# A change to a kernel

A Trainium2 kernel in raw Bass. Each change is traced through the code before it is run; then its result is given, and at the end why.

## The inputs

The reference program's inputs, by name, type and shape:

~~~text
x: float32 [32, 128, 256]
ctx_512: float32 [32, 128, 128]
L0_attn_in_proj_w: float32 [1024, 256]
L0_attn_conv_w: float32 [512, 1, 4]
L0_attn_conv_b: float32 [512]
L0_attn_x_proj_w: float32 [32, 512]
L0_attn_dt_proj_w: float32 [512, 16]
L0_attn_dt_proj_b: float32 [512]
L0_attn_D_param: float32 [512]
L0_attn_out_proj_w: float32 [256, 512]
L0_xattn_Wq: float32 [256, 256]
L0_xattn_bq: float32 [256]
L0_xattn_Wk: float32 [128, 256]
L0_xattn_bk: float32 [256]
L0_xattn_Wv: float32 [128, 256]
L0_xattn_bv: float32 [256]
L0_ffn_centroids: float32 [8, 256]
L0_ffn_ln_g: float32 [8, 256]
L0_ffn_ln_b: float32 [8, 256]
L0_ffn_w1: float32 [8, 1024, 256]
L0_ffn_b1: float32 [8, 1024]
L0_ffn_w2: float32 [8, 256, 1024]
L0_ffn_b2: float32 [8, 256]
~~~

## The kernel

This version passes the check below. Parts that the changes do not touch are left out, as marked.

~~~python
from contextlib import ExitStack
import concourse.bass as bass
from concourse import mybir
F32 = mybir.dt.float32
F32R = mybir.dt.float32r
I32 = mybir.dt.int32
ALU = mybir.AluOpType
ACT = mybir.ActivationFunctionType
X = mybir.AxisListType.X
P = 128
EPS = 1e-5
def decoder_program(nc, x, ctx, ctx_t, in_w_t, dt_w_t, dt_b, out_w_t, wq_t, wk_t, wv, bv, lane_w,
                    w1_t, w2_t, b2, out):
    NB, T, D = x.shape
    C = ctx.shape[2]
    DI = out_w_t.shape[0]
    NS = dt_w_t.shape[0]
    E, _, F = w1_t.shape
    assert T == P and C == P and NS <= 31
    KD, KI, KF = D // P, DI // P, F // P
    GB = 4
    G = NB // GB
    GT = GB * T
    TILES = NB
    SLOTS = TILES + E - 1
    RING = 4
    SP_ = 40
    assert SLOTS <= SP_ and G == 8 and E == G and KI == GB and SLOTS % RING == 3
    rows_dram = nc.dram_tensor("token_rows", (NB * T, 2 * D), F32, kind="Internal").ap()
    with ExitStack() as stack:
        def sb(name, cols, dt=F32):
            return stack.enter_context(nc.sbuf_tensor(name, [P, cols], dt))
        def sem(name):
            return stack.enter_context(nc.semaphore(name))
        def split(ap, n):
            return ap.rearrange("p (n w) -> p n w", n=n)
        bank = [stack.enter_context(nc.psum_tensor(f"bank{i}", [P, 512], F32)) for i in range(8)]
# ... lines 38 to 42 left out
        before = sb("before", P)
        small = sb("small", 256)
        cols = [0]
        def piece(n):
            a = cols[0]
            cols[0] += n
            return small[:, a:a + n]
# ... lines 50 to 62 left out
        def take(ap, spots):
            out_, at = {}, 0
            for name, n in spots:
                out_[name] = ap[:, at:at + n]
                at += n
            assert at <= ap.shape[1], (at, ap.shape)
            return out_
        lane_parts = [("conv_w", 4 * KI), ("conv_b", KI), ("d", KI), ("xp", KI * NS), ("bq", KD), ("bk", KD),
                      ("cent", KD * E), ("ln_g", KD * E), ("ln_b", KD * E), ("b1", E * KF)]
        lane_sb = sb("lane_sb", sum(n for _, n in lane_parts))
        L = take(lane_sb[:, :], lane_parts)
        conv_w_sb, conv_b_sb, d_sb, xpw_sb = split(L["conv_w"], KI), L["conv_b"], L["d"], split(L["xp"], KI)
        bq_sb, bk_sb, cent_sb = L["bq"], L["bk"], split(L["cent"], KD)
        WEIGHTS_AT = 98272
        class Placed:
            def __init__(self, at):
                self.at = at
            def __call__(self, name, n, dt=F32):
                t = nc.alloc_sbuf_tensor_at(name, [P, n], dt, offset=self.at)
                self.at += 4 * ((n + 7) // 8 * 8)
                return t[:, :]
        put = Placed(WEIGHTS_AT)
        w1_sb = put("w1_sb", E * KD * F)
        w2_sb = put("w2_sb", E * KF * D)
        weights_end = put.at
        put = Placed(WEIGHTS_AT)
# ... lines 89 to 105 left out
        B = take(arena[:, :], [("row", GB * 2 * D), ("xlT", KD * GT), ("pr", GT), ("xn", GB * D), ("xnT", KD * GT),
# ... lines 107 to 113 left out
        wq_sb, wk_sb, wqk = split(B["gT"], KD), split(B["wk"], KD), split(B["wqk"], KD)
        Dm = take(arena[:, :], [("rows", RING * 2 * D), ("xT", KD * P), ("h", F), ("hT0", F), ("hT1", F),
                                ("o", 2 * D), ("b2", E * D)])
        b2_sb = split(Dm["b2"], E)
        slot_rows = split(Dm["rows"], RING)
        xT_d = split(Dm["xT"], KD)
        hT_d = [split(Dm["hT0"], KF), split(Dm["hT1"], KF)]
        o_d = split(Dm["o"], 2)
        Cm = take(x_flat[:, :], [("lo_hot", TILES * P), ("hi_hot", TILES * SP_), ("hi_val", TILES * 2 * SP_)])
# ... lines 123 to 128 left out
        Im = take(iotas[:, :], [("e8", E), ("k128", TILES), ("lane", P), ("slot", SP_), ("tok", TILES)])
        gather_cols, scatter_cols = sb("gather_cols", RING, I32), sb("scatter_cols", 2, I32)
        gather_col = [gather_cols[:, k:k + 1] for k in range(RING)]
        scatter_col = [scatter_cols[:, k:k + 1] for k in range(2)]
        idx = sb("idx", 4 * TILES + 3 * SP_, I32)
        pos_i, hi_i, lo_i = (idx[:, k * TILES:(k + 1) * TILES] for k in range(3))
        gather_i, scatter_i, expert_i = (idx[:, 4 * TILES + k * SP_:4 * TILES + (k + 1) * SP_] for k in range(3))
        names = """ld_x0 ld_x1 ld_x ld_inw ld_lane ld_dt ld_outw ld_wb ld_ct ld_c ld_w1 ld_w2 ld_b2
# ... lines 137 to 143 left out
            c_step c_ealpha c_prefix c_slots c_map
            d_gather_col d_scatter_col d_xT_done d_xT_ready d_h_done d_h_copied d_hT_done d_hT_act d_hT_dve d_y_done d_yb
            d_o_ready d_scattered_0 d_scattered_1""".split()
        S = {n: sem(n) for n in names}
        lns = [{k: sem(f"ln{i}_{k}") for k in ("stats", "aggr", "eps", "rstd", "out")} for i in range(3)]
        gath = [sem(f"d_gathered_{i}") for i in range(RING)]
        scat = [S[f"d_scattered_{i}"] for i in range(2)]
        def ln_stats(dve, which, g):
            stats, mv, var, _ = ln_tmp[which]
            s = lns[which]
            dve.nop(nofuse=True)
            for j in range(GB):
                nc.vector.bn_stats(stats[:, j, :], x_flat[:, bass.ds(g * (GB * D) + j * D, D)]).then_inc(s["stats"], 1)
            for j in range(GB):
                dve.wait_ge(s["stats"], GB * g + j + 1)
                dve.nop(nofuse=True)
                nc.vector.bn_aggr(mv[:, j, :], stats[:, j, :]).then_inc(s["aggr"], 1)
            dve.wait_ge(s["aggr"], GB * g + GB)
            if which == 2:
                nc.vector.tensor_scalar(var[:, GB:2 * GB], mv[:, :, 1], 1 + EPS, EPS * EPS, ALU.mult, ALU.add)
            nc.vector.tensor_scalar(var[:, 0:GB], mv[:, :, 1], EPS, None, ALU.add).then_inc(s["eps"], 1)
        def ln_rstd(pool, which, g):
            _, _, var, rstd = ln_tmp[which]
            s = lns[which]
            pool.wait_ge(s["eps"], g + 1)
            nc.gpsimd.tensor_tensor(rstd, var, mhalf[:, 0:var.shape[1]], ALU.pow).then_inc(s["rstd"], 1)
        def ln_apply(dve, which, g, rstd, src, dst, done):
            mv = ln_tmp[which][1]
            for j in range(GB):
                nc.vector.tensor_scalar(dst(j), src(j), mv[:, j, 0:1], rstd[:, j:j + 1],
                                        ALU.subtract, ALU.mult).then_inc(done, 1)
        def x_tile(g, j):
            return x_flat[:, bass.ds(g * (GB * D) + j * D, D)]
        PEEL = 4
        LOOP = SLOTS // RING * RING
        block = stack.enter_context(nc.Block())
        @block.sync
        def _(sp_):
# ... lines 182 to 200 left out
            def expert_weights(e):
                sp_.dma_start(split(w1_sb[:, bass.ds(e * (KD * F), KD * F)], KD),
                              w1_t[bass.ds(e, 1)].rearrange("o (k p) f -> p (o k) f", p=P)).then_inc(S["ld_w1"], 16)
                sp_.dma_start(split(w2_sb[:, bass.ds(e * (KF * D), KF * D)], KF),
                              w2_t[bass.ds(e, 1)].rearrange("o (k p) d -> p (o k) d", p=P)).then_inc(S["ld_w2"], 16)
            def next_ct(g):
                sp_.wait_ge(S["b_scores"], g + 1)
                sp_.dma_start(split(cT_sb, GB), ctv[:, bass.ds((g + 1) * GB, GB), :]).then_inc(S["ld_ct"], 16)
            def next_c(g):
                sp_.wait_ge(S["b_g_done"], g + 1)
                sp_.dma_start(c_sb, cv[:, bass.ds((g + 1) * GB, GB), :]).then_inc(S["ld_c"], 16)
            def rows_out(g):
                sp_.wait_ge(S["b_xhat"], GB * g + GB)
                sp_.wait_ge(S["b_base"], GB * g + GB)
                sp_.dma_start(rows_dram.rearrange("(b t) w -> t b w", t=T)[:, bass.ds(g * GB, GB), :],
                              B["row"].rearrange("p (j w) -> p j w", j=GB)).then_inc(S["b_rows_out"], 16)
# ... lines 217 to 231 left out
        def _(pool):
# ... lines 233 to 236 left out
            pool.wait_ge(S["fills_set"], 3)
            nc.gpsimd.affine_select(out=ident[:, :], in_=ones[:, :], compare_op=ALU.is_equal, fill=0.0, base=0,
                                    pattern=[[-1, P]], channel_multiplier=1).then_inc(S["ident_set"], 1)
            nc.gpsimd.affine_select(out=before[:, :], in_=ones[:, :], compare_op=ALU.is_gt, fill=0.0, base=0,
                                    pattern=[[1, P]], channel_multiplier=-1).then_inc(S["ident_set"], 1)
            nc.gpsimd.memset(b_stack[0:NS + 1, :].bitcast(F32), 1.0).then_inc(S["fills_set"], 1)
            pool.wait_ge(S["ident_set"], 2)
            pool.wait_ge(S["fills_set"], 4)
            nc.gpsimd.memset(b_stack[64:64 + NS + 1, :].bitcast(F32), 1.0).then_inc(S["fills_set"], 1)
            pool.wait_ge(S["fills_set"], 5)
            def gated(g, par):
                for c in range(KI):
                    pool.wait_ge(S["a_y"], KI * g + c + 1)
                    nc.gpsimd.tensor_tensor(yv[:, c, :], yv[:, c, :], gz[par][:, c, :], ALU.mult) \
                        .then_inc(S["a_gated"], 1)
            ln_rstd(pool, 0, 0)
            ln_rstd(pool, 0, 1)
            for name, base, step, per_lane in (("e8", -E, 1, 0), ("k128", 0, P, 0), ("lane", 0, 1, 0),
                                               ("slot", 0, 1, 0), ("tok", 1, P, 1)):
                nc.gpsimd.iota(Im[name], pattern=[[step, Im[name].shape[1]]], base=base, channel_multiplier=per_lane,
                               allow_small_or_imprecise_dtypes=True).then_inc(S["consts_set"], 1)
            ln_rstd(pool, 0, 2)
            gated(0, 0)
            with pool.Fori(0, (G - 4) // 2) as it:
                for k in range(2):
                    ln_rstd(pool, 0, 2 * it + k + 3)
                    gated(2 * it + k + 1, (k + 1) % 2)
            ln_rstd(pool, 0, G - 1)
            gated(G - 3, 1)
            gated(G - 2, 0)
            ln_rstd(pool, 1, 0)
            gated(G - 1, 1)
            def add_bv(g):
                pool.wait_ge(lns[1]["out"], GB * g + GB)
                pool.nop(nofuse=True)
                for j in range(GB):
                    nc.gpsimd.tensor_tensor(x_tile(g, j), x_tile(g, j), B["bv"], ALU.add).then_inc(S["b_xbv"], 1)
            def base_rows(g):
                if not isinstance(g, int) or g > 0:
                    pool.wait_ge(S["b_rows_out"], 16 * g)
                for j in range(GB):
                    pool.wait_ge(lns[2]["out"], GB * g + j + 1)
                    pool.nop(nofuse=True)
                    nc.gpsimd.tensor_tensor(row[:, j, 1, :], x_tile(g, j), xlB[:, j, :], ALU.add) \
                        .then_inc(S["b_base"], 1)
            def rstd_b(g):
                pool.wait_ge(lns[1]["out"], GB * g)
                ln_rstd(pool, 1, g)
            rstd_b(1)
            pool.wait_ge(S["ld_wb"], 16 * 4)
            add_bv(0)
            rstd_b(2)
            def step_b(i, has_next, has_stats):
                if has_stats:
                    rstd_b(i + 3)
                if has_next:
                    add_bv(i + 1)
                ln_rstd(pool, 2, i)
                base_rows(i)
            step_b(0, True, True)
            with pool.Fori(1, G - 3) as i:
                step_b(i, True, True)
            step_b(G - 3, True, False)
            step_b(G - 2, True, False)
            step_b(G - 1, False, False)
            def gather(s, k):
                nc.gpsimd.tensor_copy(gather_col[k], gather_i[:, bass.ds(s, 1)]).then_inc(S["d_gather_col"], 1)
                pool.wait_ge(S["d_gather_col"], s + 1)
                pool.nop(nofuse=True)
                nc.gpsimd.indirect_dma_start(
                    out=slot_rows[:, k, :], out_offset=None, in_=rows_dram,
                    in_offset=bass.IndirectOffsetOnAxis(ap=gather_col[k], axis=0)).then_inc(gath[k], 16)
            def scatter(s, k):
                pool.wait_ge(S["d_o_ready"], s + 1)
                pool.nop(nofuse=True)
                nc.gpsimd.tensor_copy(scatter_col[k], scatter_i[:, bass.ds(s, 1)]).then_inc(S["d_scatter_col"], 1)
                pool.wait_ge(S["d_scatter_col"], s + 1)
                pool.nop(nofuse=True)
                nc.gpsimd.indirect_dma_start(
                    out=out.rearrange("b t d -> (b t) d"), in_=o_d[:, k, :], in_offset=None,
                    out_offset=bass.IndirectOffsetOnAxis(ap=scatter_col[k], axis=0),
                    bounds_check=NB * T - 1, oob_is_err=False).then_inc(scat[k], 16)
            pool.wait_ge(S["b_rows_out"], 16 * G)
            pool.wait_ge(S["b_stage_copied"], G + 3)
            pool.wait_ge(S["c_map"], 1)
            for s in range(RING):
                gather(s, s)
            pool.wait_ge(S["c_map"], 2)
            def serve(s, k, more=True):
                scatter(s, k % 2)
                if more:
                    gather(s + RING, k)
            with pool.Fori(0, LOOP // RING - 1) as it:
                for k in range(RING):
                    serve(RING * it + k, k)
            for s in range(LOOP - RING, SLOTS):
                serve(s, s % RING, s + RING < SLOTS)
            pool.wait_ge(scat[0], 16 * ((SLOTS + 1) // 2))
            pool.wait_ge(scat[1], 16 * (SLOTS // 2))
        @block.tensor
        def _(pe):
            matmul = nc.tensor.matmul
            def transpose_xn(g):
                pe.wait_ge(lns[0]["out"], GB * g + GB)
                for k in range(KD):
                    if not isinstance(g, int) or g > 0:
                        pe.wait_ge(S["a_gz"], KI * (g - 1) + k + 1)
                    for j in range(GB):
                        mm = nc.tensor.transpose(bank[k][:, j * P:(j + 1) * P], xnA[:, j, k * P:(k + 1) * P], ident[:, :])
                    mm.then_inc(S["a_transposed"], 1)
            def in_proj(g, c, first_col, to, done):
                lhs = [w[:, k, first_col + c * P:first_col + (c + 1) * P] for w in (inw_hi, inw_lo) for k in range(KD)]
                for k in range(2 * KD):
                    pe.wait_ge(S["a_xnT_hi"], KD * g + k % KD + 1)
                    matmul(to, lhs[k], xnT_hi[:, k % KD, :], start=(k == 0), stop=False)
                for k in range(KD):
                    pe.wait_ge(S["a_xnT_lo"], KD * g + k + 1)
                    mm = matmul(to, lhs[k], xnT_lo[:, k, :], start=False, stop=(k == KD - 1))
                mm.then_inc(done, 1)
            def x_part(g):
                for c in range(KI):
                    if not isinstance(g, int) or g > 0:
                        pe.wait_ge(S["a_abs"], GB * (g - 1) + c + 1)
                    in_proj(g, c, 0, bank[2 + c][:, :], S["a_x_done"])
            def z_part(g, resid_before=True):
                for c in range(KI):
                    if c >= 2:
                        pe.wait_ge(S["a_taps"], 3 * KI * g + 2 * KI + c - 1)
                    elif resid_before:
                        pe.wait_ge(S["a_resid"], 2 * (g - 2) + c + 1)
                    in_proj(g, c, DI, bank[c][:, :], S["a_z_done"])
            def x_proj(g, par):
                for c in range(KI):
                    pe.wait_ge(S["a_xs"], KI * g + c + 1)
                    mm = matmul(bank[6][0:NS, :], xpw_sb[:, c, :], xs[par][:, c, :], start=(c == 0), stop=(c == KI - 1))
                mm.then_inc(S["a_xp_done"], 1)
            def dt_proj(g):
                pe.wait_ge(S["a_b_hi"], 2 * g + 2)
                pe.wait_ge(S["a_b_lo"], g + 1)
                for j in range(GB):
                    if j < 2:
                        pe.wait_ge(S["a_gz"], KI * g + j + 3)
                    tokens = b_stack[:, j * P:(j + 1) * P]
                    matmul(bank[2 + j][:, :], tokens, dtw_stack[:, 0:DI], start=True, stop=True).then_inc(S["a_dt_done"], 1)
                for j in range(GB):
                    mm = matmul(bank[6][:, 2 * j:2 * j + 2], b_stack[:, j * P:(j + 1) * P], dtw_stack[:, DI:DI + 2],
                                start=True, stop=True)
                mm.then_inc(S["a_dt_done"], 1)
            def alpha_rows(g):
                for j in range(GB):
                    pe.wait_ge(S["a_diag"], GB * g + j + 1)
                    mm = matmul(bank[7][:, j * P:(j + 1) * P], ones[:, :], diag[:, j * P:(j + 1) * P],
                                start=True, stop=True)
                mm.then_inc(S["a_alpha_rows"], 1)
            def out_proj(g):
                pe.wait_ge(S["a_gated"], KI * g + KI)
                for j in range(GB):
                    for c in range(KI):
                        mm = matmul(bank[j // 2][:, (j % 2) * D:(j % 2) * D + D],
                                    yv[:, c, j * P:(j + 1) * P], outw_sb[:, c, :], start=(c == 0), stop=(c == KI - 1))
                    mm.then_inc(S["a_out_done"], 1)
            def step_a(g, par, has_prev=True, has_next=True):
                x_proj(g, par)
                if has_next:
                    transpose_xn(g + 1)
                dt_proj(g)
                if has_next:
                    x_part(g + 1)
                if has_prev:
                    out_proj(g - 1)
                alpha_rows(g)
                if has_next:
                    z_part(g + 1, has_prev)
# ... lines 410 to 441 left out
            def transpose_b(src, done):
                for k in range(KD):
                    for j in range(GB):
                        mm = nc.tensor.transpose(bank[k][:, j * P:(j + 1) * P], src[:, j, k * P:(k + 1) * P], ident[:, :])
                    mm.then_inc(done, 1)
            def xn_t(n):
                pe.wait_ge(lns[1]["out"], GB * n + GB)
                transpose_b(xnB, S["b_transposed"])
            def xl_t(n, n_xn):
                pe.wait_ge(lns[2]["out"], GB * n + GB)
                pe.wait_ge(S["b_xnT_ready"], KD * n_xn)
                transpose_b(xlB, S["b_xl_transposed"])
            def q_part(n):
                pe.wait_ge(S["b_xnT_ready"], KD * n + KD)
                for k in range(KD):
                    mm = matmul(bank[4][:, :], wqk[:, k, :], xnTB[:, k, :], start=(k == 0), stop=(k == KD - 1))
                mm.then_inc(S["b_q_done"], 1)
            def scores(n):
                pe.wait_ge(S["b_q_ready"], n + 1)
                pe.wait_ge(S["ld_ct"], 16 * n + 16)
                for j in range(GB):
                    mm = matmul(bank[5][:, j * P:(j + 1) * P], B["q"][:, j * P:(j + 1) * P],
                                cT_sb[:, j * P:(j + 1) * P], start=True, stop=True)
                mm.then_inc(S["b_scores"], 1)
            def probs_t(i):
                pe.wait_ge(S["b_probs"], GB * i + GB)
                for j in range(GB):
                    mm = nc.tensor.transpose(bank[6][:, j * P:(j + 1) * P], pr[:, j, :], ident[:, :])
                mm.then_inc(S["b_prT_done"], 1)
            def g_part(i, stages):
                pe.wait_ge(S["b_prT_ready"], i + 1)
                pe.wait_ge(S["ld_c"], 16 * i + 16)
                pe.wait_ge(S["b_stage_copied"], stages)
                for j in range(GB):
                    mm = matmul(bank[7][:, j * P:(j + 1) * P], c_sb[:, j, :], B["prT"][:, j * P:(j + 1) * P],
                                start=True, stop=True)
                mm.then_inc(S["b_g_done"], 1)
            def v_part(i):
                pe.wait_ge(S["b_gT_ready"], i + 1)
                for j in range(GB):
                    if j % 2 == 0 and (not isinstance(i, int) or i > 0):
                        pe.wait_ge(S["b_x2"], GB * (i - 1) + j + 2)
                    matmul(bank[2 + j // 2][:, (j % 2) * D:(j % 2) * D + D], B["gT"][:, j * P:(j + 1) * P],
                           B["wv"], start=True, stop=True).then_inc(S["b_v_done"], 1)
            def stage(n, with_shift=True, with_aff=True):
                if with_shift:
                    pe.wait_ge(S["b_xnT_ready"], KD * n + KD)
# ... lines 489 to 505 left out
            pe.wait_ge(S["a_resid"], 2 * G)
            xn_t(1)
            scores(0)
            q_part(1)
            pe.wait_ge(S["b_stage_copied"], 1)
            stage(1, with_aff=False)
            def step_b(i, has_prev=True, has_next=True, has_stage=True, has_xn=True):
                probs_t(i)
                if has_next:
                    scores(i + 1)
                if has_xn:
                    xn_t(i + 2)
                g_part(i, i + 2)
                if has_prev:
                    xl_t(i - 1, i + 3 if has_xn else G)
                v_part(i)
                if has_stage:
                    stage(i + 2, with_shift=has_xn, with_aff=has_prev)
                if has_xn:
                    q_part(i + 2)
            step_b(0, has_prev=False)
            with pe.Fori(1, G - 3) as i:
                step_b(i)
            step_b(G - 3)
            step_b(G - 2, has_xn=False)
            step_b(G - 1, has_next=False, has_xn=False)
            pe.wait_ge(S["b_xlT_ready"], KD * (G - 1))
            xl_t(G - 1, G)
            pe.wait_ge(S["b_stage_copied"], G + 2)
            stage(G + 2, with_shift=False)
            pe.wait_ge(S["c_step"], 5)
            matmul(bank[0][:, 0:TILES * E], before[:, :], Rm["hot"], start=True, stop=True)
            matmul(bank[1][:, 0:TILES * E], ones[:, :], Rm["hot"], start=True, stop=True).then_inc(S["c_prefix"], 1)
            for j in range(TILES):
                pe.wait_ge(S["c_slots"], j // GB + 1)
                mm = matmul(bank[2][:, 0:2 * SP_], split(Cm["lo_hot"], TILES)[:, j, :],
                            split(Cm["hi_val"], TILES)[:, j, :], start=(j == 0), stop=(j == TILES - 1))
            mm.then_inc(S["c_prefix"], 1)
            def xT(s, k, turn):
                pe.wait_ge(gath[k], 16 * turn + 16)
                if not isinstance(s, int) or s > 0:
                    pe.wait_ge(S["d_xT_ready"], KD * s)
                for d in range(KD):
                    mm = nc.tensor.transpose(bank[0][:, d * P:(d + 1) * P], slot_rows[:, k, d * P:(d + 1) * P], ident[:, :])
                mm.then_inc(S["d_xT_done"], 1)
            def hidden(s):
                e = pe.value_load(expert_i[0:1, bass.ds(s, 1)], min_val=0, max_val=E - 1)
                pe.wait_ge(S["d_xT_ready"], KD * s + KD)
                for half in range(2):
                    if not isinstance(s, int) or s > 0:
                        pe.wait_ge(S["d_h_copied"], 2 * (s - 1) + half + 1)
                    for k in range(KD):
                        mm = matmul(bank[2 + half][:, :], xT_d[:, k, :],
                                    w1_sb[:, bass.ds(e * (KD * F) + k * F + half * 512, 512)],
                                    start=(k == 0), stop=(k == KD - 1))
                    mm.then_inc(S["d_h_done"], 1)
            def hidden_t(s):
                for half in range(2):
                    pe.wait_ge(S["d_h_copied"], 2 * s + half + 1)
                    if not isinstance(s, int) or s > 0:
                        pe.wait_ge(S["d_hT_act"] if half == 0 else S["d_hT_dve"], 4 * s)
                    for f in range(4):
                        kf = 4 * half + f
                        mm = nc.tensor.transpose(bank[4 + half][:, f * P:(f + 1) * P], Dm["h"][:, kf * P:(kf + 1) * P], ident[:, :])
                    mm.then_inc(S["d_hT_done"], 1)
            def y_part(s, par):
                e = pe.value_load(expert_i[0:1, bass.ds(s, 1)], min_val=0, max_val=E - 1)
                if not isinstance(s, int) or s > 0:
                    pe.wait_ge(S["d_yb"], s)
                for f in range(KF):
                    pe.wait_ge(S["d_hT_act"] if f < 4 else S["d_hT_dve"], 4 * s + f % 4 + 1)
                    mm = matmul(bank[6][:, 0:D], hT_d[par][:, f, :], w2_sb[:, bass.ds(e * (KF * D) + f * D, D)],
                                start=(f == 0), stop=(f == KF - 1))
                mm.then_inc(S["d_y_done"], 1)
            def slot(s, k, turn, ahead=3):
                if ahead > 1:
                    hidden(s + 2)
                if ahead > 0:
                    hidden_t(s + 1)
                if ahead > 2:
                    xT(s + 3, (k + 3) % RING, turn)
                y_part(s, k % 2)
            pe.wait_ge(S["c_map"], 2)
            pe.wait_ge(S["ld_w1"], 16 * E)
            pe.wait_ge(S["ld_w2"], 16 * E)
            xT(0, 0, 0)
            hidden(0)
            xT(1, 1, 0)
            hidden(1)
            hidden_t(0)
            xT(2, 2, 0)
            for s in range(PEEL):
                slot(s, s, (s + 3) // RING)
            with pe.Fori(0, (LOOP - PEEL - RING) // RING) as it:
                for k in range(RING):
                    slot(RING * it + k + PEEL, k, it + 1 + (k + 3) // RING)
            for s in range(LOOP - RING, SLOTS):
                slot(s, s % RING, (s + 3) // RING, ahead=min(3, SLOTS - 1 - s))
        @block.scalar
        def _(act):
            act_ = nc.scalar.activation
            act.dma_start(inw_raw, in_w_t.rearrange("(k p) n -> p k n", p=P)).then_inc(S["ld_inw"], 16)
            def copy_xnT(g):
                for k in range(KD):
                    act.wait_ge(S["a_transposed"], KD * g + k + 1)
                    act_(xnT_hi[:, k, :], bank[k][:, :], ACT.Copy).then_inc(S["a_xnT_hi"], 1)
            def first_tap(g):
                for c in range(KI):
                    act.wait_ge(S["a_x_done"], KI * g + c + 1)
                    act_(xc[:, c, :], bank[2 + c][:, :], ACT.Identity, bias=conv_b_sb[:, c:c + 1],
                         scale=conv_w_sb[:, c, 3:4]).then_inc(S["a_first_tap"], 1)
            def silu_x(g, par):
                for c in range(KI):
                    act.wait_ge(S["a_taps"], 3 * KI * g + 2 * KI + c + 1)
                    act_(xs[par][:, c, :], xc[:, c, :], ACT.Silu).then_inc(S["a_xs"], 1)
            def silu_z(g, par):
                for c in range(KI):
                    act.wait_ge(S["a_z_done"], KI * g + c + 1)
                    act_(gz[par][:, c, :], bank[c][:, :], ACT.Silu).then_inc(S["a_gz"], 1)
            def copy_b(g):
                act.wait_ge(S["a_xp_done"], g + 1)
                act_(b_stack[0:NS, :], bank[6][0:NS, :], ACT.Copy).then_inc(S["a_b_hi"], 1)
                act.wait_ge(S["a_b_hi"], 2 * g + 1)
                act_(b_stack[64:64 + NS, :], b_stack[0:NS, :], ACT.Copy).then_inc(S["a_b_hi"], 1)
            def softplus_exp(g):
                for j in range(GB):
                    act.wait_ge(S["a_dt_done"], (GB + 1) * g + j + 1)
                    act_(sp[:, j, :], bank[2 + j][:, :], ACT.Abs, accum_out=abs_sum[:, j:j + 1]).then_inc(S["a_abs"], 1)
                for j in range(GB):
                    act.wait_ge(S["a_abs"], GB * g + j + 1)
                    act_(sp[:, j, :], sp[:, j, :], ACT.Exp, scale=-1.0).then_inc(S["a_exp"], 1)
            def softplus_ln(g):
                for j in range(GB):
                    act.wait_ge(S["a_exp"], GB * g + j + 1)
                    act_(sp[:, j, :], sp[:, j, :], ACT.Ln, bias=1.0, accum_out=ln_sum[:, j:j + 1]).then_inc(S["a_ln"], 1)
            def exp_alpha(g):
                act.wait_ge(S["a_sp_sum"], g + 1)
                act_(exp_a, sp_sum, ACT.Exp, scale=-1.0 / DI).then_inc(S["a_exp_a"], 1)
            def copy_alpha(g):
                act.wait_ge(S["a_alpha_rows"], g + 1)
                act_(alpha_all, bank[7][:, :], ACT.Copy).then_inc(S["a_alpha_copied"], 1)
            act.wait_ge(S["ld_inw"], 16)
            act_(inw_hi, inw_raw, ACT.Copy).then_inc(S["inw_hi_set"], 1)
            copy_xnT(0)
            act.wait_ge(S["ld_lane"], 16)
            first_tap(0)
            silu_x(0, 0)
            silu_z(0, 0)
            act.wait_ge(S["fills_set"], 5)
            def step_a(g, par, has_next=True):
                copy_b(g)
                if has_next:
# ... lines 658 to 664 left out
                if has_next:
                    silu_x(g + 1, 1 - par)
                    silu_z(g + 1, 1 - par)
            step_a(0, 0)
            with act.Fori(0, (G - 4) // 2) as it:
# ... lines 670 to 674 left out
            def normalise(n):
                act.wait_ge(S["b_nbias"], n + 1)
                if not isinstance(n, int) or n > 0:
                    act.wait_ge(S["b_transposed"], KD * n)
                for j in range(GB):
                    act_(xnB[:, j, :], x_tile(n, j), ACT.Identity, bias=att_nbias[:, j:j + 1],
                         scale=ln_tmp[1][3][:, j:j + 1]).then_inc(lns[1]["out"], 1)
            def copy_xn_t(n):
                for k in range(KD):
                    act.wait_ge(S["b_transposed"], KD * n + k + 1)
                    act_(xnTB[:, k, :], bank[k][:, :], ACT.Copy).then_inc(S["b_xnT_ready"], 1)
            def copy_xl_t(n):
                for k in range(KD):
                    act.wait_ge(S["b_xl_transposed"], KD * n + k + 1)
                    act_(xlTB[:, k, :], bank[k][:, :], ACT.Copy).then_inc(S["b_xlT_ready"], 1)
            def copy_q(n):
                act.wait_ge(S["b_q_done"], n + 1)
                act_(B["q"], bank[4][:, :], ACT.Identity, bias=q_bias).then_inc(S["b_q_ready"], 1)
            def exp_scores(n):
                act.wait_ge(S["b_neg"], n + 1)
                for j in range(GB):
                    act_(pr[:, j, :], bank[5][:, j * P:(j + 1) * P], ACT.Exp, bias=att_neg[:, j:j + 1],
                         accum_out=att_sum[:, j:j + 1]).then_inc(S["b_probs"], 1)
            def copy_prT(i):
                act.wait_ge(S["b_prT_done"], i + 1)
                act_(B["prT"], bank[6][:, :], ACT.Copy).then_inc(S["b_prT_ready"], 1)
            def copy_gT(i):
                act.wait_ge(S["b_g_done"], i + 1)
                act_(B["gT"], bank[7][:, :], ACT.Copy).then_inc(S["b_gT_ready"], 1)
# ... lines 704 to 716 left out
            normalise(2)
            def step_b(i, has_prev=True, has_next=True, has_xn=True, has_stats=True):
                copy_prT(i)
                if has_xn:
                    copy_xn_t(i + 2)
                copy_gT(i)
                if has_next:
                    exp_scores(i + 1)
                if has_prev:
                    copy_xl_t(i - 1)
                if has_stats:
                    normalise(i + 3)
                if has_xn:
                    copy_q(i + 2)
# ... lines 731 to 739 left out
            def copy_h(s):
                for half in range(2):
                    if not isinstance(s, int) or s > 0:
                        act.wait_ge(S["d_hT_done"], 2 * (s - 1) + half + 1)
                    act.wait_ge(S["d_h_done"], 2 * s + half + 1)
                    act_(Dm["h"][:, half * 512:(half + 1) * 512], bank[2 + half][:, :], ACT.Copy).then_inc(S["d_h_copied"], 1)
            def relu_lo(s, par):
                e = act.value_load(expert_i[0:1, bass.ds(s, 1)], min_val=0, max_val=E - 1)
                act.wait_ge(S["d_hT_done"], 2 * s + 1)
                if not isinstance(s, int) or s > 1:
                    act.wait_ge(S["d_y_done"], s - 1)
                for f in range(4):
                    act_(hT_d[par][:, f, :], bank[4][:, f * P:(f + 1) * P], ACT.Relu,
                         bias=L["b1"][:, bass.ds(e * KF + f, 1)]) \
                        .then_inc(S["d_hT_act"], 1)
            act.wait_ge(S["c_map"], 2)
# ... lines 756 to 770 left out
        def _(dve):
            v = nc.vector
            stt = nc.vector.scalar_tensor_tensor
            def ln_out(g):
                dve.wait_ge(lns[0]["rstd"], g + 1)
                ln_apply(dve, 0, g, ln_tmp[0][3], lambda j: x_tile(g, j), lambda j: xnA[:, j, :], lns[0]["out"])
            def xnT_rest(g):
                for k in range(KD):
                    dve.wait_ge(S["a_xnT_hi"], KD * g + k + 1)
                    v.tensor_tensor(xnT_lo[:, k, :], bank[k][:, :], xnT_hi[:, k, :], ALU.subtract) \
                        .then_inc(S["a_xnT_lo"], 1)
            def b_rest(g):
                dve.wait_ge(S["a_b_hi"], 2 * g + 1)
                v.tensor_tensor(b_stack[32:32 + NS, :], bank[6][0:NS, :], b_stack[0:NS, :], ALU.subtract) \
                    .then_inc(S["a_b_lo"], 1)
            def conv(g, tap):
                for c in range(KI):
                    if tap == 1:
                        dve.wait_ge(S["a_first_tap"], KI * g + c + 1)
                    else:
                        dve.wait_ge(S["a_taps"], 3 * KI * g + KI * (tap - 2) + c + 1)
                    late = split(xc[:, c, :], GB)[:, :, tap:T]
                    stt(late, split(bank[2 + c][:, :], GB)[:, :, 0:T - tap], conv_w_sb[:, c, 3 - tap:4 - tap], late,
                        ALU.mult, ALU.add).then_inc(S["a_taps"], 1)
            def alphas(g):
                dve.wait_ge(S["a_dt_done"], (GB + 1) * g + GB + 1)
                dve.wait_ge(S["a_ln"], GB * g + GB)
                v.tensor_tensor(twice_relu, abs_sum, bank[6][:, 0:2 * GB:2], ALU.add).then_inc(S["a_twice_relu"], 1)
                dve.wait_ge(S["a_twice_relu"], g + 1)
                stt(sp_sum, twice_relu, 0.5, ln_sum, ALU.mult, ALU.add).then_inc(S["a_sp_sum"], 1)
                dve.wait_ge(S["a_exp_a"], g + 1)
                v.tensor_scalar(exp_a1, exp_a, 1.0, None, ALU.add).then_inc(S["a_exp_a1"], 1)
                dve.wait_ge(S["a_exp_a1"], g + 1)
                v.reciprocal(alpha, exp_a1).then_inc(S["a_alpha"], 1)
                dve.wait_ge(S["a_alpha"], g + 1)
                for j in range(GB):
                    v.tensor_scalar(diag[:, j * P:(j + 1) * P], ident[:, :], alpha[:, j:j + 1], None,
                                    ALU.mult).then_inc(S["a_diag"], 1)
            def scan_chunk(g, c):
                dve.wait_ge(S["a_u"], KI * g + c + 1)
                v.tensor_tensor_scan(uu[:, c, :], alpha_all, uu[:, c, :], 0.0, ALU.mult, ALU.add).then_inc(S["a_scan"], 1)
            def y_chunk(g, par, c):
                dve.wait_ge(S["a_scan"], KI * g + c + 1)
                stt(yv[:, c, :], uu[:, c, :], neg_d[:, c:c + 1], xs[par][:, c, :], ALU.mult, ALU.add) \
                    .then_inc(S["a_y"], 1)
            def recurrence(g, par):
                dve.wait_ge(S["a_alpha_copied"], g + 1)
                v.memset(split(alpha_all, GB)[:, :, 0:1], 0.0).then_inc(S["a_alpha_zeroed"], 1)
                for c in range(KI):
                    stt(uu[:, c, :], bank[7][:, :], 1.0, xs[par][:, c, :], ALU.subtract, ALU.mult).then_inc(S["a_u"], 1)
                dve.wait_ge(S["a_alpha_zeroed"], g + 1)
                scan_chunk(g, 0)
                scan_chunk(g, 1)
                y_chunk(g, par, 0)
                scan_chunk(g, 2)
                y_chunk(g, par, 1)
                scan_chunk(g, 3)
            def resid(g):
                for half in range(2):
                    dve.wait_ge(S["a_out_done"], GB * g + 2 * half + 2)
                    dst = x_flat[:, bass.ds(g * (GB * D) + half * 2 * D, 2 * D)]
                    v.tensor_tensor(dst, bank[half][:, :], dst, ALU.add).then_inc(S["a_resid"], 1)
            dve.wait_ge(S["ld_x0"], 16)
            ln_stats(dve, 0, 0)
            ln_out(0)
            dve.wait_ge(S["inw_hi_set"], 1)
            v.tensor_tensor(inw_lo, inw_raw, inw_hi, ALU.subtract).then_inc(S["inw_lo_set"], 1)
            xnT_rest(0)
            dve.wait_ge(S["ld_x1"], 16)
            ln_stats(dve, 0, 1)
            dve.wait_ge(S["ld_lane"], 16)
            v.tensor_scalar(neg_d, d_sb, -1.0, None, ALU.mult).then_inc(S["neg_d_set"], 1)
            conv(0, 1)
            conv(0, 2)
            ln_out(1)
            conv(0, 3)
            dve.wait_ge(S["ld_dt"], 16 * 6)
            v.tensor_reduce(dtw_raw[:, DI:DI + 1], dtw_raw[:, 0:DI], X, ALU.add).then_inc(S["dt_rowsum"], 1)
            dve.wait_ge(S["dt_rowsum"], 1)
            v.tensor_copy(dtw_raw[:, DI + 1:DI + 2], dtw_raw[:, DI:DI + 1]).then_inc(S["dt_rowsum"], 1)
            dve.wait_ge(S["dt_rowsum"], 2)
            v.tensor_copy(dtw_round, dtw_raw).then_inc(S["dt_rounded"], 1)
            dve.wait_ge(S["dt_rounded"], 1)
            v.tensor_copy(dtw_stack[0:64, :], dtw_raw[0:64, :])
            v.tensor_tensor(dtw_stack[64:P, :], dtw_raw[64:P, :], dtw_round[64:P, :], ALU.subtract) \
                .then_inc(S["dt_split"], 1)
            dve.wait_ge(S["ld_x"], 16)
            dve.wait_ge(S["ident_set"], 2)
            dve.wait_ge(S["neg_d_set"], 1)
            def step_a(g, par, has_prev=True, has_next=True, stats=0):
                b_rest(g)
                if has_prev:
                    y_chunk(g - 1, 1 - par, 2)
                    y_chunk(g - 1, 1 - par, 3)
                if has_next:
                    xnT_rest(g + 1)
                if stats is not None:
                    ln_stats(dve, stats, g + 2 if stats == 0 else 0)
                if has_next:
                    conv(g + 1, 1)
                    conv(g + 1, 2)
                if stats == 0:
                    ln_out(g + 2)
                alphas(g)
                if has_prev:
                    resid(g - 1)
                if has_next:
                    conv(g + 1, 3)
                recurrence(g, par)
            step_a(0, 0, has_prev=False)
            with dve.Fori(0, (G - 4) // 2) as it:
                for k in range(2):
                    step_a(2 * it + k + 1, (k + 1) % 2)
            step_a(G - 3, 1)
            step_a(G - 2, 0, stats=None)
            dve.wait_ge(S["a_resid"], 2)
            step_a(G - 1, 1, has_next=False, stats=1)
            y_chunk(G - 1, 1, 2)
            y_chunk(G - 1, 1, 3)
            def scale_and_bias(n):
                dve.wait_ge(lns[1]["rstd"], n + 1)
                stt(att_nbias, ln_tmp[1][1][:, :, 0], -1.0, ln_tmp[1][3], ALU.mult, ALU.mult).then_inc(S["b_nbias"], 1)
            def sums_rcp(i):
                dve.wait_ge(S["b_probs"], GB * i + GB)
                v.reciprocal(att_rcp, att_sum).then_inc(S["b_rcp"], 1)
            def score_max(n):
                dve.wait_ge(S["b_stage_copied"], n + 1)
                dve.wait_ge(S["b_scores"], n + 1)
                v.tensor_reduce(att_max, split(bank[5][:, :], GB), X, ALU.max).then_inc(S["b_max"], 1)
                dve.wait_ge(S["b_max"], n + 1)
                v.tensor_tensor(att_top, att_max, shift, ALU.add).then_inc(S["b_top"], 1)
                dve.wait_ge(S["b_top"], n + 1)
                v.tensor_tensor(att_neg, shift, att_top, ALU.subtract).then_inc(S["b_neg"], 1)
            def add_attn(i):
                dve.wait_ge(S["b_rcp"], i + 1)
                dve.wait_ge(S["b_xbv"], GB * i + GB)
                for j in range(GB):
                    dve.wait_ge(S["b_v_done"], GB * i + 2 * (j // 2) + 2)
                    stt(x_tile(i, j), bank[2 + j // 2][:, (j % 2) * D:(j % 2) * D + D], att_rcp[:, j:j + 1],
                        x_tile(i, j), ALU.mult, ALU.add).then_inc(S["b_x2"], 1)
            def copy_stage(n, with_shift=True, with_aff=True):
                dve.wait_ge(S["b_stage_done"], n + 1)
                if with_shift:
                    if not isinstance(n, int) or n > 0:
                        dve.wait_ge(S["b_neg"], n)
                    ins = v.tensor_scalar(shift, bank[7][:, GB * E:GB * E + GB], bq_bk, None, ALU.add)
                if with_aff:
                    ins = v.tensor_copy(affs[:, bass.ds((n - 3) * GB, GB), :], split(bank[7][:, 0:GB * E], GB))
                ins.then_inc(S["b_stage_copied"], 1)
            def normalised_twice(i):
                rstd = ln_tmp[2][3]
                if not isinstance(i, int) or i > 0:
                    dve.wait_ge(S["b_xl_transposed"], KD * i)
                    dve.wait_ge(S["b_base"], GB * i)
                dve.wait_ge(lns[2]["rstd"], i + 1)
                ln_apply(dve, 2, i, rstd[:, 0:GB], lambda j: x_tile(i, j), lambda j: xlB[:, j, :], lns[2]["out"])
                if not isinstance(i, int) or i > 0:
                    dve.wait_ge(S["b_rows_out"], 16 * i)
                ln_apply(dve, 2, i, rstd[:, GB:2 * GB], lambda j: x_tile(i, j), lambda j: row[:, j, 0, :], S["b_xhat"])
            scale_and_bias(0)
            dve.wait_ge(S["a_resid"], 2 * 2)
            ln_stats(dve, 1, 1)
            resid(G - 1)
            scale_and_bias(1)
            dve.wait_ge(S["a_resid"], 2 * G)
            ln_stats(dve, 1, 2)
            copy_stage(0, with_aff=False)
            score_max(0)
            copy_stage(1, with_aff=False)
            scale_and_bias(2)
            def step_b(i, has_prev=True, has_next=True, has_stage=True, has_xn=True, has_stats=True):
                sums_rcp(i)
                if has_next:
                    score_max(i + 1)
                if has_stats:
                    ln_stats(dve, 1, i + 3)
                add_attn(i)
                if has_stats:
                    scale_and_bias(i + 3)
                dve.wait_ge(S["b_x2"], GB * i + GB)
                ln_stats(dve, 2, i)
                if has_stage:
                    copy_stage(i + 2, with_shift=has_xn, with_aff=has_prev)
                normalised_twice(i)
# ... lines 955 to 962 left out
            def step(ins):
                ins.then_inc(S["c_step"], 1)
                steps[0] += 1
                dve.wait_ge(S["c_step"], steps[0])
            hot, tot = split(Rm["hot"], TILES), split(Rm["tot"], TILES)
            def over_e(ap):
                return ap.rearrange("p (t o) -> p t o", o=1).broadcast_to([P, TILES, E])
            def over_t(ap, n=TILES):
                return ap.rearrange("p (o e) -> p o e", o=1).broadcast_to([P, n, ap.shape[1]])
# ... lines 972 to 979 left out
            dve.wait_ge(S["c_ealpha"], 1)
            step(v.tensor_scalar(Rm["ealpha"], Rm["ealpha"], 1.0, None, ALU.add))
            step(v.reciprocal(Rm["max"], Rm["ealpha"]))
            dve.wait_ge(S["c_prefix"], 1)
# ... lines 984 to 1001 left out
            step(v.tensor_copy(pos_i, Rm["pos"]))
            step(v.tensor_scalar(hi_i, pos_i, 7, None, ALU.logical_shift_right))
            step(v.tensor_copy(Rm["hi"], hi_i))
            step(stt(Rm["lo"], Rm["hi"], -float(P), Rm["pos"], ALU.mult, ALU.add))
            lo_hot, hi_hot = split(Cm["lo_hot"], TILES), split(Cm["hi_hot"], TILES)
            hi_val = split(Cm["hi_val"], TILES)
            def wide(ap, n):
                m = ap.shape[1]
                return ap.rearrange("p (t o) -> p t o", o=1).broadcast_to([P, m, n])
# ... lines 1011 to 1019 left out
            for half, n in ((0, TILES), (TILES, SP_ - TILES)):
                step(v.tensor_tensor(ge[:, 0:n], Im["slot"][:, half:half + n].rearrange("p (s o) -> p s o", o=1)
                                     .broadcast_to([P, n, E]), over_t(ends, n), ALU.is_ge))
                step(v.tensor_reduce(slot_e[:, half:half + n], ge[:, 0:n], X, ALU.add))
            v.tensor_scalar(expert_i, slot_e[:, 0:SP_], float(E - 1), None, ALU.min)
            dve.wait_ge(S["c_prefix"], 2)
            vmap = Rm["cand"][:, 0:SP_]
# ... lines 1027 to 1033 left out
            def load_e(s):
                return dve.value_load(expert_i[0:1, bass.ds(s, 1)], min_val=0, max_val=E - 1)
            lng_f, lnb_f, b1_f = L["ln_g"], L["ln_b"], L["b1"]
            def affine(s):
                e = load_e(s)
                dve.wait_ge(S["d_xT_done"], s + 1)
                if not isinstance(s, int) or s > 0:
                    dve.wait_ge(S["d_h_done"], 2 * s)
                for k in range(KD):
                    v.tensor_scalar(xT_d[:, k, :], bank[0][:, k * P:(k + 1) * P], lng_f[:, bass.ds(e + k * E, 1)],
                                    lnb_f[:, bass.ds(e + k * E, 1)], ALU.mult, ALU.add).then_inc(S["d_xT_ready"], 1)
            def relu_hi(s, par):
                e = load_e(s)
                dve.wait_ge(S["d_hT_done"], 2 * s + 2)
                if not isinstance(s, int) or s > 1:
                    dve.wait_ge(S["d_y_done"], s - 1)
                for f in range(4, 8):
                    v.tensor_scalar(hT_d[par][:, f, :], bank[5][:, (f - 4) * P:(f - 3) * P],
                                    b1_f[:, bass.ds(e * KF + f, 1)], 0.0, ALU.add, ALU.max).then_inc(S["d_hT_dve"], 1)
            def finish(s, place, k, turn):
                e = load_e(s)
                dve.wait_ge(S["d_y_done"], s + 1)
                if not isinstance(s, int) or s > 1:
                    dve.wait_ge(scat[k], 16 * turn)
                v.tensor_tensor(o_d[:, k, :], bank[6][:, 0:D], Dm["b2"][:, bass.ds(e * D, D)], ALU.add).then_inc(S["d_yb"], 1)
                dve.wait_ge(S["d_yb"], s + 1)
                stt(o_d[:, k, :], o_d[:, k, :], slot_alpha[:, bass.ds(s, 1)], slot_rows[:, place, D:2 * D],
                    ALU.mult, ALU.add).then_inc(S["d_o_ready"], 1)
            def slot(s, k, turn, ahead=3):
                if ahead > 0:
                    relu_hi(s + 1, (k + 1) % 2)
                if ahead > 2:
                    affine(s + 3)
                finish(s, k, k % 2, turn)
            dve.wait_ge(S["c_map"], 2)
            dve.wait_ge(S["c_step"], steps[0])
# ... lines 1070 to 1074 left out
            for s in range(PEEL):
                slot(s, s, s // 2)
            with dve.Fori(0, (LOOP - PEEL - RING) // RING) as it:
                for k in range(RING):
                    slot(RING * it + k + PEEL, k, 2 * it + 2 + k // 2)
            for s in range(LOOP - RING, SLOTS):
                slot(s, s % RING, s // 2, ahead=min(3, SLOTS - 1 - s))
def kernel(**inputs):
    import numpy as np
    import concourse.bacc as bacc
    from concourse.bass_utils import run_bass_kernel_spmd
    def t(name, axes=None):
        a = np.asarray(inputs[name])
        return np.ascontiguousarray(a if axes is None else np.transpose(a, axes))
    def lanes(a):
        return a.reshape(a.shape[0] // P, P, -1).transpose(1, 0, 2).reshape(P, -1)
# ... lines 1091 to 1107 left out
    for name, a in arrays:
        feeds[f"in_{name}"] = a
        args.append(nc.dram_tensor(f"in_{name}", a.shape, mybir.dt.from_np(a.dtype), kind="ExternalInput").ap())
    shape = inputs["x"].shape
    args.append(nc.dram_tensor("layer_out", shape, F32, kind="ExternalOutput").ap())
# ... lines 1113 to 1116 left out
~~~

## The check

Each version is built for the chip and then run in the instruction-level simulator with its race detector on. The run must end, and the outputs must be finite and agree with the reference within bounds. A version can fail by a data race, a semaphore race, a deadlock, NaN or inf, wrong values, a read of memory that it has not written, or a refusal by the build. The simulator fills memory that was never written with NaN and refuses most reads of bytes that still belong to an earlier tile. The race detector takes semaphore waits and drains, with what follows from them, as order. Queue order serves between TensorE's matmuls and transposes, except in the row-tile case below; on another engine it does not order a compute instruction's write after an earlier compute instruction's read, whatever the distance. It also counts as data races, when nothing orders them, two engines on one PSUM bank and 32-partition quadrant, reads included; two matmuls from different row tiles of one tiling mode into one bank and quadrant; and two Pool instructions in which different Q7 cores both read or both write the same 16 partitions, the cores being counted from each operand's start partition. A wait on an engine's compute instruction covers its earlier compute instructions. Most reads of SBUF or PSUM bytes last written under another tensor's name are refused, padding included.

## Change 1, to the kernel above

~~~diff
--- before.py
+++ after.py
@@ -299,8 +299,13 @@
             step_b(G - 3, True, False)
             step_b(G - 2, True, False)
             step_b(G - 1, False, False)
-            def gather(s, k):
+            def gather(s, k, after=None):
+                if after is not None:
+                    pool.wait_ge(S["d_xT_done"], after + 1)
+                    pool.nop(nofuse=True)
                 nc.gpsimd.tensor_copy(gather_col[k], gather_i[:, bass.ds(s, 1)]).then_inc(S["d_gather_col"], 1)
+                if after is not None:
+                    pool.wait_ge(S["d_o_ready"], after + 1)
                 pool.wait_ge(S["d_gather_col"], s + 1)
                 pool.nop(nofuse=True)
                 nc.gpsimd.indirect_dma_start(
@@ -323,9 +328,9 @@
                 gather(s, s)
             pool.wait_ge(S["c_map"], 2)
             def serve(s, k, more=True):
+                if more:
+                    gather(s + RING, k, after=s)
                 scatter(s, k % 2)
-                if more:
-                    gather(s + RING, k)
             with pool.Fori(0, LOOP // RING - 1) as it:
                 for k in range(RING):
                     serve(RING * it + k, k)
@@ -568,11 +573,13 @@
                         kf = 4 * half + f
                         mm = nc.tensor.transpose(bank[4 + half][:, f * P:(f + 1) * P], Dm["h"][:, kf * P:(kf + 1) * P], ident[:, :])
                     mm.then_inc(S["d_hT_done"], 1)
-            def y_part(s, par):
+            def y_part(s, par, between=lambda: None):
                 e = pe.value_load(expert_i[0:1, bass.ds(s, 1)], min_val=0, max_val=E - 1)
                 if not isinstance(s, int) or s > 0:
                     pe.wait_ge(S["d_yb"], s)
                 for f in range(KF):
+                    if f == KF // 2:
+                        between()
                     pe.wait_ge(S["d_hT_act"] if f < 4 else S["d_hT_dve"], 4 * s + f % 4 + 1)
                     mm = matmul(bank[6][:, 0:D], hT_d[par][:, f, :], w2_sb[:, bass.ds(e * (KF * D) + f * D, D)],
                                 start=(f == 0), stop=(f == KF - 1))
@@ -583,8 +590,9 @@
                 if ahead > 0:
                     hidden_t(s + 1)
                 if ahead > 2:
-                    xT(s + 3, (k + 3) % RING, turn)
-                y_part(s, k % 2)
+                    y_part(s, k % 2, lambda: xT(s + 3, (k + 3) % RING, turn))
+                else:
+                    y_part(s, k % 2)
             pe.wait_ge(S["c_map"], 2)
             pe.wait_ge(S["ld_w1"], 16 * E)
             pe.wait_ge(S["ld_w2"], 16 * E)
@@ -866,11 +874,11 @@
                     xnT_rest(g + 1)
                 if stats is not None:
                     ln_stats(dve, stats, g + 2 if stats == 0 else 0)
+                if stats == 0:
+                    ln_out(g + 2)
                 if has_next:
                     conv(g + 1, 1)
                     conv(g + 1, 2)
-                if stats == 0:
-                    ln_out(g + 2)
                 alphas(g)
                 if has_prev:
                     resid(g - 1)
~~~

### Trace

1. The hunks, in diff order.
 - Pool `gather` gains `after`. When it is given, the function waits on `d_xT_done` before the copy into `gather_col[k]`, and on `d_o_ready` before the indirect DMA into `slot_rows[:, k, :]`.
 - Pool `serve` issues `gather(s + RING, k, after=s)` ahead of `scatter(s, k % 2)`.
 - PE `y_part` gains `between`, called at f == KF // 2 while the group in bank 6 is open.
 - PE `slot` passes `xT(s + 3, ...)` (bank 0, `gath`, `d_xT_ready`, `d_xT_done`) as that callback when ahead > 2.
 - DVE `step_a` moves `ln_out(g + 2)` (reads x_flat, mv and rstd; writes `xnA`) ahead of `conv(g + 1, 1)` and `conv(g + 1, 2)`.

2. Sizes. G = 8 and GB = 4 give NB = TILES = 32. With E = 8, SLOTS = 39 and LOOP = 36. The Pool loop has 8 trips, covering s = 0..31 and gathers 4..35. The static tail s = 32..38 gathers 36, 37 and 38 for s = 32, 33, 34. Every slot is gathered once, as before.

3. Could the early copy into `gather_col[k]` overwrite an index that the gather of slot s still reads? The old order put `scatter`'s wait on `d_o_ready` in front. Now `pool.wait_ge(S["d_xT_done"], after + 1)` and a nop stand there. For s = 0, k = 0 the wait is for 1. PE raises it in `xT(0, 0, 0)` after `pe.wait_ge(gath[k], 16 * turn + 16)`, meaning 16 on `gath[0]`. The full 16 says that the DMA has landed, and so that it has read its offsets. For s = 17, k = 1, the wait is for 18, and `xT(17)` waited for 16·4+16 = 80 on `gath[1]`, the fifth gather there. For s = 34, k = 2, the wait is for 35 and `xT(34)` waited for 144, the ninth. Only `xT` raises `d_xT_done`, and PE matmuls complete in program order, so the count names the slot. The copy is ordered.

4. Could the gather overwrite `slot_rows[:, k, :]` under a reader? The readers of slot s are the transposes in `xT(s)`, using the first D columns, and `finish(s)`, whose `stt` reads `slot_rows[:, place, D:2 * D]`. The first are covered by `d_xT_done` >= s + 1. The second raises `d_o_ready` itself, and `pool.wait_ge(S["d_o_ready"], after + 1)` comes before the DMA. That wait, the one on `d_gather_col` and the nop all precede `indirect_dma_start`. With s = 0 the waits are 1 and 5; four early gathers plus this copy give 5. With s = 34 they are 35 and 39. Both readers are held off.

5. Semaphore counting on `gath[k]`: the gather of s + 4 is issued only after slot s's 16 increments were seen through PE, so two DMAs never share that semaphore in flight. The Trainium skill warns that intermediate counts from overlapping DMAs mislead (the DMA page); that overlap does not arise here.

6. Does `scatter(s)` lose anything by coming second? It keeps its own wait on `d_o_ready` s + 1. `finish(s)` waited `scat[k]` >= 16 * (s // 2) from s = 2 on, so scatter s - 2 has finished reading both `scatter_col[k]` and `o_d[:, k, :]`. The copy and the DMA keep the `d_scatter_col` wait between them. Adjacent Pool copies touch different columns from the same start partition, so each Q7 core stays on its own partitions.

7. Can the new Pool order and the new PE order wait on each other? PE slot s runs hidden(s + 2), hidden_t(s + 1), half of y_part(s), xT(s + 3), then the other half. xT(s + 3) needs gather s + 3, which for s >= 1 Pool issues in serve(s - 1) after `d_o_ready` >= s, raised by finish(s - 1). That finish needs y_part(s - 1), already past on PE, and scatter s - 3, which Pool issued earlier. Trip s = 1: xT(4) needs gather 4, which needs finish(0), which needs y_part(0). Trip s = 0 uses gather 3 from the prologue. At s = 35, xT(38) needs gather 38, issued in serve(34), which needs finish(34). No cycle on the gather side.

8. The DVE side of that order: xT(s + 3) also waits for `d_xT_ready` KD * (s + 3), from affine(s + 2), which DVE runs in slot s - 1 before finish(s - 1). The second half of y_part(s) waits for `d_hT_dve`, from relu_hi(s), also in DVE slot s - 1. DVE slot s then runs relu_hi(s + 1), which needs hidden_t(s + 1), issued before y_part(s); affine(s + 3), which needs xT(s + 3) and `d_h_done` 2(s + 3) from hidden(s + 2); and finish(s), which needs the end of y_part(s). PE reaches each of these without needing DVE slot s. For s >= 36, ahead is at most 2 and y_part runs without a callback.

9. Do transposes inside the open accumulation group harm it? The group is in bank 6, started at f = 0; the transposes write bank 0. The Trainium skill (PSUM page) has a first matmul clear written-bits only in its own bank and quadrants, so bank 6 keeps its bits. Both use full 128-row operands, so no second row tile appears. Bank 0's last reader, affine(s + 2), is waited for through `d_xT_ready`. The value `e` is loaded before the callback and still used after it; the callback loads no value.

10. Does the moved `ln_out(g + 2)` overwrite `xnA` while `transpose_xn(g + 1)` reads it? Formerly conv(g + 1, 1) supplied an order through `a_first_tap`. Now the last waits ahead of it are in `xnT_rest(g + 1)`: `dve.wait_ge(S["a_xnT_hi"], KD * g + k + 1)` for every k. ACT's `copy_xnT` raises that only after `act.wait_ge(S["a_transposed"], KD * g + k + 1)`, and PE raises `a_transposed` on the last transpose of each k. So after the last k, all KD·GB reads of `xnA` are complete. `has_next` is true in each call with stats == 0 (g = 0..5). The same chain orders bn_aggr's rewrite of mv after ln_out(g + 1).

11. Can that move deadlock? `ln_out(g + 2)` waits for rstd g + 3. Pool issues ln_rstd(0, g + 2) after gated(g - 1): the sequence is rstd 2, gated 0, rstd 3, gated 1, on to rstd 7 after gated 4. gated(g - 1) needs `a_y` up to KI * g, raised by y_chunk(g - 1, 2) and (g - 1, 3), which DVE issues earlier in the same step_a(g). For g = 0 no gated call stands in front. At g = 5, rstd 7 needs gated(4), whose chunks precede it. The eps increment comes from ln_stats(0, g + 2), also ahead. ACT's step_a is partly left out, but copy_xnT(g + 1) was already awaited before this place. Nothing in the chain needs conv(g + 1).

12. Did conv or alphas rely on ln_out standing between them? conv tap 2 waits for tap 1 through `a_taps`; alphas waits for `a_dt_done` and `a_ln`; neither touches `xnA`, mv or rstd. DVE now holds the Pool order earlier, which only adds order.

13. Weighing. No fault has appeared. The riskiest new access is the earlier write of `xnA`, closed by the `a_xnT_hi` waits in xnT_rest(g + 1); next is the early `gather_col[k]` copy, closed by `d_xT_done`. The forecast is that the version passes; the remaining doubt lies in lines not printed.

Verdict before the run: it passes the check (chance of passing: 90 in 100).

### Result

The version passed the check.

## Why change 1 passed

A near version failed with a data race:

~~~text
RaceCondition: Single-core race (core 0)
WRITE(gather_cols) without proper synchronization with prior op READ(gather_cols) that updates d_gathered_0 to 16, but this WRITE only waited on d_gathered_0 >= 0.
Prior Instruction I-483 :  PL DMACopy out=[dt.float32@arena_set:[[10240, 128], [1, 512]]] in=[dt.float32@token_rows_set:[[512, 4096], [1, 512]], dt.int32@gather_cols_set:[[4, 128], [1, 1]], R[Pool_last_index_481]] queue=qPoolDynamic mode=Copy oob_is_err=True cce_op=AluOpType.bypass single_packet=False ant_dge_precooked=False  update:S[d_gathered_0]+=16
[cut]
~~~

From that version to this one:

~~~diff
--- before.py
+++ after.py
@@ -301,4 +301,7 @@
             step_b(G - 1, False, False)
             def gather(s, k, after=None):
+                if after is not None:
+                    pool.wait_ge(S["d_xT_done"], after + 1)
+                    pool.nop(nofuse=True)
                 nc.gpsimd.tensor_copy(gather_col[k], gather_i[:, bass.ds(s, 1)]).then_inc(S["d_gather_col"], 1)
                 if after is not None:
@@ -872,9 +875,9 @@
                 if stats is not None:
                     ln_stats(dve, stats, g + 2 if stats == 0 else 0)
+                if stats == 0:
+                    ln_out(g + 2)
                 if has_next:
                     conv(g + 1, 1)
                     conv(g + 1, 2)
-                if stats == 0:
-                    ln_out(g + 2)
                 alphas(g)
                 if has_prev:
~~~

The easiest place to break was the copy into `gather_col[k]`, now issued ahead of `scatter(s, k % 2)`. In the kernel before the change, scatter's `pool.wait_ge(S["d_o_ready"], s + 1)` stood in front of that copy. `finish(s)` raises that count from data which the earlier gather delivered, so the earlier DMA had finished with its index column.

With the order swapped, `pool.wait_ge(S["d_xT_done"], after + 1)` keeps it right. `xT(s)` raises that count only after `pe.wait_ge(gath[k], 16 * turn + 16)`, so the gather of slot s has landed before its offsets are overwritten.

The near version lacks this wait and its nop. Its message names the pair: a WRITE of `gather_cols` against the READ by I-483, the DMA copy that brings `d_gathered_0` to 16, where the write "only waited on d_gathered_0 >= 0". That fits `gather(4, 0)` copying into column 0 while the gather of slot 0 may still read it. The near version's `d_o_ready` wait comes after the copy: it guards `slot_rows`, not the index column.

The deciding rule comes from the message and the DMA page: the DMA's full completion count (16 for the first gather on a semaphore, 16 more for each later one), reached directly or through another engine, frees what that DMA reads.

On a chip. No chip run of this version is shown, and a pass in the simulator leaves that open.

The trace in hindsight. The forecast was right. Step 3 decided it: it followed `d_xT_done` back to `gath[k]`, with waits 1, 18 and 35 against gather counts 16, 80 and 144, and all six recount correctly. Step 4 closed the other buffer of the same DMA through `d_o_ready`. One clause of step 10 is false as written: the waits in `xnT_rest(g + 1)` are not the last ahead of the moved write, since the `stats` and `aggr` waits of `ln_stats` and the `rstd` wait of `ln_out` come after them. The `a_xnT_hi` waits still order the write, so its conclusion stands. Step 13 ranked the `xnA` write above the index column. The near version failed on the index column, but it still had `ln_out(g + 2)` after the two conv calls, so its run does not test that ranking. The result settles the doubt about a deadlock in steps 7, 8 and 11 for the simulated run. Step 11 rested partly on ACT's `step_a`, whose lines are partly left out; the ACT loop that feeds `d_hT_act` is also unprinted, and step 8 did not trace it.

To carry over. When a gather is moved ahead of a call whose wait also protected its index column, check that a wait reaching the earlier gather's full completion count stands before the copy into that column, and not only before the new DMA.
